# A change to a kernel

A Trainium2 kernel in Tile for eight cores. Each change is traced through the code before it is run; then its result is given, and at the end why.

## The inputs

From the reference program:

~~~python
kernel_name = 'mk_cond_resid_d4_seqx_r4_45e015'
~~~

The reference program's inputs, by name, type and shape, before any split over the cores:

~~~text
x: bfloat16 [2, 1024, 256]
cond_1024: bfloat16 [2, 256]
L0_cond_W_q: bfloat16 [256, 256]
L0_cond_b_q: bfloat16 [256]
L0_cond_W_kv: bfloat16 [256, 512]
L0_cond_b_kv: bfloat16 [512]
L0_cond_no_op_k: bfloat16 [1, 16, 1, 16]
L0_cond_no_op_v: bfloat16 [1, 16, 1, 16]
L0_cond_W_proj: bfloat16 [256, 256]
L0_cond_b_proj: bfloat16 [256]
L1_cond_router_w: bfloat16 [8, 256]
L1_cond_router_t_w: bfloat16 [8, 256]
L1_cond_router_bias: bfloat16 [8]
L1_cond_sw1: bfloat16 [512, 256]
L1_cond_sw3: bfloat16 [512, 256]
L1_cond_sw2: bfloat16 [256, 512]
L1_cond_rw1: bfloat16 [8, 128, 256]
L1_cond_rw2: bfloat16 [8, 256, 128]
L2_cond_weight_matrix: bfloat16 [512, 256]
L2_cond_W_proj: bfloat16 [256, 256]
L2_cond_b_proj: bfloat16 [256]
L3_cond_Wx: bfloat16 [256, 1024]
L3_cond_Wh: bfloat16 [256, 1024]
L3_cond_b: bfloat16 [1024]
~~~

## The kernel

This version passes the check below.

~~~python
import concourse.bass as bass
import concourse.tile as tile
from concourse import mybir
BF = mybir.dt.bfloat16
F32 = mybir.dt.float32
U32 = mybir.dt.uint32
AF = mybir.ActivationFunctionType
OP = mybir.AluOpType
NC = 8
S = 64
HALF = 2.0 ** -0.5
CUT = 15 * S + S // 2
EARLY = 16
def input_shard_spec():
    return {}
class Front:
    def __init__(self, tc, ins, pl, condT, ident_bf, banks):
        self.tc, self.nc, self.ins, self.pool, self.tiles = tc, tc.nc, ins, pl, {}
        self.condT, self.ident_bf = condT, ident_bf
        self.banks, self.turn = banks, 0
    def tile(self, shape, dt, name):
        if name not in self.tiles:
            self.tiles[name] = self.pool.tile(shape, dt, name=name)
        return self.tiles[name]
    def ps(self, shape, dt=F32, bank=None):
        if bank is None:
            bank = self.turn % 6
            self.turn += 1
        n = 1
        for d in shape[1:]:
            n *= d
        t = self.banks[bank]
        t = t[0:shape[0], 0:n] if dt == F32 else t[0:shape[0], 0:(n + 1) // 2].bitcast(dt)
        if len(shape) == 2:
            return t
        return t.rearrange("p (a b) -> p a b", b=shape[2])
    def load(self, Wh, xin, t0, sw):
        nc, ins = self.nc, self.ins
        def w(q, name, key, pat, **kw):
            ap = ins[key].rearrange(pat, **kw)
            t = self.tile(list(ap.shape), BF, name=name)
            q.dma_start(out=t[:], in_=ap)
            setattr(self, name, t)
        self.rows = self.tile([12, 128], BF, name="rows")
        self.crow = self.tile([2, 256], BF, name="crow")
        self.brow = self.tile([128, 1024], BF, name="brow")
        self.rb = self.tile([128, 8], BF, name="rb")
        for b in range(2):
            nc.scalar.dma_start(out=self.crow[b:b + 1, :], in_=ins["cond_1024"][bass.ds(1 - sw if b else sw, 1), :])
        self.load_x(xin, t0, sw)
        r0 = 0
        self.col = {}
        for k, n, q in [("L0_cond_b_kv", 4, nc.scalar), ("L0_cond_no_op_k", 2, nc.scalar), ("L0_cond_no_op_v", 2, nc.gpsimd),
                        ("L0_cond_b_q", 2, nc.gpsimd), ("L0_cond_b_proj", 2, nc.gpsimd)]:
            ap = ins[k].rearrange("(m p) -> m p", p=128) if "_b_" in k else ins[k].rearrange("a (m h) b d -> (a m b) (h d)", m=2)
            q.dma_start(out=self.rows[r0:r0 + n, :], in_=ap)
            self.col[k] = r0
            r0 += n
        w(nc.scalar, "Wkv", "L0_cond_W_kv", "(m p) n -> p m n", p=128)
        w(nc.sync, "Wq", "L0_cond_W_q", "(m p) n -> p m n", p=128)
        w(nc.sync, "Wpr", "L0_cond_W_proj", "(m p) n -> p m n", p=128)
        w(nc.gpsimd, "rtw", "L1_cond_router_w", "e d -> e d")
        w(nc.gpsimd, "rttw", "L1_cond_router_t_w", "e d -> e d")
        w(nc.sync, "sw1", "L1_cond_sw1", "(a p) d -> p a d", p=128)
        w(nc.sync, "sw3", "L1_cond_sw3", "(a p) d -> p a d", p=128)
        w(nc.sync, "rw1", "L1_cond_rw1", "e p d -> p e d")
        nc.gpsimd.dma_start(out=self.rb[:], in_=ins["L1_cond_router_bias"].rearrange("(o e) -> o e", o=1).to_broadcast([128, 8]))
        w(nc.gpsimd, "lrow", "L2_cond_b_proj", "(m p) -> m p", p=128)
        nc.vector.memset(self.brow[:], 0.0)
        nc.gpsimd.dma_start(out=self.brow[0:1, :], in_=ins["L3_cond_b"].rearrange("(o e) -> o e", o=1))
        w(nc.sync, "sw2", "L1_cond_sw2", "(a p) h -> p a h", p=128)
        self.rw2 = self.tile([128, 8, 2, 128], BF, name="rw2")
        nc.sync.dma_start(out=self.rw2[:], in_=ins["L1_cond_rw2"].rearrange("e (a p) h -> p e a h", p=128))
        w(nc.sync, "Wp2", "L2_cond_W_proj", "(m p) n -> p m n", p=128)
        w(nc.sync, "Wm", "L2_cond_weight_matrix", "(m p) n -> p m n", p=128)
        w(nc.sync, "Wx", "L3_cond_Wx", "(m p) n -> p m n", p=128)
        nc.sync.dma_start(out=Wh[:], in_=ins["L3_cond_Wh"].rearrange("(m p) n -> p m n", p=128))
    def load_x(self, xin, t0, sw=None):
        for b in range(2):
            rows = bass.ds(b, 1) if sw is None else bass.ds(1 - sw if b else sw, 1)
            self.nc.sync.dma_start(out=xin[S * b:S * b + S, :], in_=self.ins["x"][rows, bass.ds(t0, S), :].rearrange("a t d -> (a t) d"))
    def consts(self):
        nc = self.nc
        self.ident = ident = self.tile([128, 128], F32, name="ident")
        for t in (self.ident_bf, ident):
            nc.gpsimd.memset(t[:], 1.0)
            nc.gpsimd.affine_select(out=t[:], in_=t[:], pattern=[[-1, 128]], compare_op=OP.is_equal, fill=0.0, base=0, channel_multiplier=1)
        warm = self.tile([1, 2], F32, name="warm")
        nc.vector.memset(warm[:], 0.0)
        nc.scalar.activation(warm[:], warm[:], AF.Sigmoid)
        self.ones = self.tile([128, 128], BF, name="ones")
        nc.vector.memset(self.ones[:], 1.0)
        self.Kd = self.tile([128, 2, 2, 16], BF, name="Kd")
        self.Vd = self.tile([128, 2, 2, 16], BF, name="Vd")
        nc.vector.memset(self.Kd[:], 0.0)
        nc.vector.memset(self.Vd[:], 0.0)
    def consts2(self):
        nc = self.nc
        self.mask = mask = self.tile([128, 8], F32, name="mask")
        nc.gpsimd.memset(mask[:], 1.0)
        nc.gpsimd.affine_select(out=mask[:], in_=mask[:], pattern=[[-16, 8]], compare_op=OP.is_ge, fill=0.0, base=0, channel_multiplier=1)
        nc.gpsimd.affine_select(out=mask[:], in_=mask[:], pattern=[[16, 8]], compare_op=OP.is_ge, fill=0.0, base=15, channel_multiplier=-1)
        self.bsel = bsel = self.tile([2, 128], F32, name="bsel")
        nc.gpsimd.memset(bsel[:], 1.0)
        nc.gpsimd.affine_select(out=bsel[:], in_=bsel[:], pattern=[[1, 128]], compare_op=OP.is_ge, fill=0.0, base=0, channel_multiplier=-S)
        nc.gpsimd.affine_select(out=bsel[:], in_=bsel[:], pattern=[[-1, 128]], compare_op=OP.is_ge, fill=0.0, base=S - 1, channel_multiplier=S)
        self.sel8 = self.tile([8, 8, 128], BF, name="sel8")
        nc.gpsimd.tensor_copy(self.sel8[:], self.ident[0:8, 0:8].unsqueeze(2).to_broadcast([8, 8, 128]))
        self.iot = self.tile([128, 2, 8], F32, name="iot")
        nc.gpsimd.iota(self.iot[:], pattern=[[0, 2], [1, 8]], base=0, channel_multiplier=0, allow_small_or_imprecise_dtypes=True)
    def columns(self):
        nc, ib, condT = self.nc, self.ident_bf, self.condT
        ct = self.ps([128, 64], BF)
        for m in range(2):
            nc.tensor.transpose(ct[:, 24 + 2 * m:26 + 2 * m], self.crow[:, 128 * m:128 * m + 128], ib[0:2, 0:2])
        nc.tensor.transpose(ct[:, 0:12], self.rows[:], ib[0:12, 0:12])
        nc.vector.tensor_copy(condT[:], ct[:, 24:28].rearrange("p (m b) -> p m b", m=2))
        self.cols = self.tile([128, 12], F32, name="cols")
        nc.vector.tensor_copy(self.cols[:], ct[:, 0:12])
    def c(self, k, i, n=1):
        return self.cols[:, self.col[k] + i:self.col[k] + i + n]
    def keys(self):
        nc, condT = self.nc, self.condT
        kvp = self.ps([128, 4, 2])
        for j in range(4):
            for m in range(2):
                nc.tensor.matmul(kvp[:, j, :], lhsT=self.Wkv[:, m, 128 * j:128 * j + 128], rhs=condT[:, m, :], start=(m == 0), stop=(m == 1))
        kvd = self.tile([128, 4, 2], F32, name="kvd")
        off = self.tile([128, 4], F32, name="off")
        nc.vector.tensor_sub(off[:], self.c("L0_cond_b_kv", 0, 4), self.c("L0_cond_no_op_k", 0, 4))
        nc.vector.tensor_tensor(kvd[:], kvp[:], off[:].unsqueeze(2).to_broadcast([128, 4, 2]), OP.add)
        for m in range(2):
            nc.vector.tensor_tensor(self.Kd[:, :, m, 8 * m:8 * m + 8], self.mask[:].unsqueeze(1).to_broadcast([128, 2, 8]),
                                    kvd[:, m, :].unsqueeze(2).to_broadcast([128, 2, 8]), OP.mult)
        for m in range(2):
            nc.vector.tensor_tensor(self.Vd[:, :, m, 8 * m:8 * m + 8], self.mask[:].unsqueeze(1).to_broadcast([128, 2, 8]),
                                    kvd[:, 2 + m, :].unsqueeze(2).to_broadcast([128, 2, 8]), OP.mult)
        self.v0 = self.tile([128, 2], BF, name="v0")
        nc.vector.tensor_copy(self.v0[:], self.c("L0_cond_no_op_v", 0, 2))
    def values(self):
        nc = self.nc
        Wpr = self.Wpr
        self.PV = self.tile([16, 2, 256], BF, name="PV")
        pv = self.ps([16, 2, 256])
        for b in range(2):
            for m in range(2):
                nc.tensor.matmul(pv[:, b, :], lhsT=self.Vd[:, b, m, :], rhs=Wpr[:, m, :], start=(m == 0), stop=(m == 1))
        nc.vector.tensor_copy(self.PV[:], pv[:])
        oc = self.ps([128, 2])
        for j in range(2):
            for m in range(2):
                nc.tensor.matmul(oc[:, j:j + 1], lhsT=Wpr[:, m, 128 * j:128 * j + 128], rhs=self.v0[:, m:m + 1], start=(m == 0), stop=(m == 1))
        self.ocol = self.tile([128, 2], F32, name="ocol")
        nc.vector.tensor_tensor(self.ocol[:], oc[:], self.c("L0_cond_b_proj", 0, 2), OP.add)
    def utter(self):
        nc, condT = self.nc, self.condT
        up = self.ps([128, 2, 2])
        for j in range(2):
            for m in range(2):
                nc.tensor.matmul(up[:, j, :], lhsT=self.Wp2[:, m, 128 * j:128 * j + 128], rhs=condT[:, m, :], start=(m == 0), stop=(m == 1))
        lt = self.ps([128, 2], BF)
        nc.tensor.transpose(lt[:], self.lrow[:], self.ident_bf[0:2, 0:2])
        lcol = self.tile([128, 2], F32, name="lcol")
        nc.vector.tensor_copy(lcol[:], lt[:])
        u0 = self.tile([128, 2, 2], F32, name="u0")
        nc.vector.tensor_tensor(u0[:], up[:], lcol[:].unsqueeze(2).to_broadcast([128, 2, 2]), OP.add)
        ue = self.tile([128, 2, 2], F32, name="ue")
        nc.scalar.activation(ue[:], u0[:], AF.Erf, scale=HALF)
        self.uT = self.tile([128, 2, 2], BF, name="uT")
        nc.vector.scalar_tensor_tensor(self.uT[:], ue[:], 1.0, u0[:], OP.add, OP.mult)
    def utter2(self):
        nc = self.nc
        cu = self.ps([2, 256])
        for m in range(2):
            nc.tensor.matmul(cu[:], lhsT=self.uT[:, m, :], rhs=self.Wm[:, m, :], start=(m == 0), stop=(m == 1))
        self.cu = self.tile([2, 256], F32, name="cu")
        nc.vector.tensor_scalar(self.cu[:], cu[:], 0.5, None, OP.mult)
    def doubled(self):
        nc = self.nc
        self.brow2 = self.tile([128, 256], BF, name="brow2")
        self.Wx2 = self.tile([128, 2, 256], BF, name="Wx2")
        for d, a in ((self.brow2[:], self.brow[:, 768:1024]), (self.Wx2[:], self.Wx[:, :, 768:1024]), (self.Wh2, self.Wh[:, :, 768:1024])):
            nc.gpsimd.tensor_scalar(d, a, 2.0, None, OP.mult)
    def router_w(self):
        nc = self.nc
        rp = self.ps([128, 2, 16], BF)
        for m in range(2):
            nc.tensor.transpose(rp[:, m, 0:8], self.rtw[:, 128 * m:128 * m + 128], self.ident_bf[0:8, 0:8])
            nc.tensor.transpose(rp[:, m, 8:16], self.rttw[:, 128 * m:128 * m + 128], self.ident_bf[0:8, 0:8])
        self.rT = self.tile([128, 2, 8], F32, name="rT")
        rtT = self.tile([128, 2, 8], BF, name="rtT")
        nc.vector.tensor_copy(self.rT[:], rp[:, :, 0:8])
        nc.vector.tensor_copy(rtT[:], rp[:, :, 8:16])
        tp = self.ps([2, 8])
        for m in range(2):
            nc.tensor.matmul(tp[:], lhsT=self.condT[:, m, :], rhs=rtT[:, m, :], start=(m == 0), stop=(m == 1))
        self.tb = self.tile([2, 8], F32, name="tb")
        nc.vector.tensor_copy(self.tb[:], tp[:])
    def transposed(self, dst, blocks, eng):
        nc = self.nc
        p = self.ps([128, len(blocks), 128], BF)
        for i, blk in enumerate(blocks):
            nc.tensor.transpose(p[:, i, :], blk, self.ident_bf[:])
        if eng is nc.scalar:
            nc.scalar.copy(dst, p[:])
        else:
            eng.tensor_copy(dst, p[:])
    def fill(self, n, rhs):
        w = rhs.shape[-1]
        for _ in range(n):
            self.nc.tensor.matmul(self.junk[:, 8:8 + w], lhsT=self.ident_bf[:], rhs=rhs, start=True, stop=True, skip_group_check=True)
    def up_w(self):
        nc = self.nc
        self.s1T = self.tile([128, 8, 128], BF, name="s1T")
        self.s3T = self.tile([128, 8, 128], BF, name="s3T")
        self.transposed(self.s1T[:], [self.sw1[:, a, 128 * m:128 * m + 128] for a in range(4) for m in range(2)], nc.scalar)
        self.transposed(self.s3T[:], [self.sw3[:, a, 128 * m:128 * m + 128] for a in range(4) for m in range(2)], nc.vector)
    def up_w2(self):
        nc = self.nc
        self.r1T = self.tile([128, 16, 128], BF, name="r1T")
        for i in range(2):
            self.transposed(self.r1T[:, 8 * i:8 * i + 8], [self.rw1[:, e, 128 * m:128 * m + 128] for e in range(4 * i, 4 * i + 4) for m in range(2)],
                            nc.vector if i else nc.scalar)
    def down_s(self):
        nc = self.nc
        self.s2T = self.tile([128, 4, 256], BF, name="s2T")
        self.transposed(self.s2T[:].rearrange("p a (m d) -> p (a m) d", m=2), [self.sw2[:, m, 128 * a:128 * a + 128] for a in range(4) for m in range(2)], nc.scalar)
        self.r2T = self.tile([128, 8, 256], BF, name="r2T")
    def down_r(self, i):
        self.transposed(self.r2T[:, 4 * i:4 * i + 4, :].rearrange("h e (a d) -> h (e a) d", a=2),
                        [self.rw2[:, e, a, :] for e in range(4 * i, 4 * i + 4) for a in range(2)], self.nc.vector if i else self.nc.scalar)
    def run(self, xin, xz, x3t, first, xzs):
        nc, ib = self.nc, self.ident_bf
        def prep(f, *a):
            if first:
                f(*a)
        prep(self.columns)
        xp = self.ps([128, 2, 128], BF)
        for m in range(2):
            nc.tensor.transpose(xp[:, m, :], xin[:, 128 * m:128 * m + 128], ib[:])
        xTb = self.tile([128, 2, 128], BF, name="xTb")
        nc.vector.tensor_copy(xTb[:], xp[:])
        prep(self.keys)
        q = self.ps([128, 2, 128])
        for j in range(2):
            for m in range(2):
                nc.tensor.matmul(q[:, j, :], lhsT=self.Wq[:, m, 128 * j:128 * j + 128], rhs=xTb[:, m, :], start=(m == 0), stop=(m == 1))
        qT = self.tile([128, 2, 128], BF, name="qT")
        nc.scalar.activation(qT[:, 0, :], q[:, 0, :], AF.Identity, bias=self.c("L0_cond_b_q", 0))
        nc.vector.tensor_scalar(qT[:, 1, :], q[:, 1, :], self.c("L0_cond_b_q", 1), None, OP.add)
        sc = self.ps([16, 128])
        for b in range(2):
            for m in range(2):
                nc.tensor.matmul(sc[:, S * b:S * b + S], lhsT=self.Kd[:, b, m, :], rhs=qT[:, m, S * b:S * b + S], start=(m == 0), stop=(m == 1))
        w1 = self.tile([16, 128], BF, name="w1")
        nc.scalar.activation(w1[:], sc[:], AF.Sigmoid)
        prep(self.values)
        prep(self.router_w)
        prep(self.up_w)
        a = self.ps([128, 2, 128])
        for j in range(2):
            for b in range(2):
                nc.tensor.matmul(a[:, j, S * b:S * b + S], lhsT=self.PV[:, b, 128 * j:128 * j + 128], rhs=w1[:, S * b:S * b + S], start=True, stop=True)
        x1 = self.tile([128, 2, 128], F32, name="x1")
        x1b = self.tile([128, 2, 128], BF, name="x1b")
        for j in range(2):
            nc.vector.scalar_tensor_tensor(x1[:, j, :], a[:, j, :], self.ocol[:, j:j + 1], xTb[:, j, :], OP.add, OP.add)
        nc.scalar.copy(x1b[:], x1[:])
        lg = self.ps([128, 8])
        nc.tensor.matmul(lg[:], lhsT=self.bsel[:], rhs=self.tb[:], start=True, stop=False)
        for m in range(2):
            nc.tensor.matmul(lg[:], lhsT=x1[:, m, :], rhs=self.rT[:, m, :], start=False, stop=(m == 1))
        s = self.tile([128, 8], F32, name="s")
        nc.scalar.activation(s[:], lg[:], AF.Sigmoid)
        se = self.tile([128, 8], F32, name="se")
        nc.vector.tensor_add(se[:], s[:], self.rb[:])
        mx = self.tile([128, 8], F32, name="mx")
        ix = self.tile([128, 8], U32, name="ix")
        nc.vector.max(mx[:], se[:])
        nc.vector.max_index(ix[:], mx[:], se[:])
        ixf = self.tile([128, 2], F32, name="ixf")
        nc.vector.tensor_copy(ixf[:], ix[:, 0:2])
        oh = self.tile([128, 2, 8], F32, name="oh")
        nc.vector.tensor_tensor(oh[:], self.iot[:], ixf[:].unsqueeze(2).to_broadcast([128, 2, 8]), OP.is_equal)
        tk = self.tile([128, 8], F32, name="tk")
        nc.vector.tensor_add(tk[:], oh[:, 0, :], oh[:, 1, :])
        ssel = self.tile([128, 8], F32, name="ssel")
        den = self.tile([128, 4], F32, name="den")
        nc.vector.tensor_mul(ssel[:], s[:], tk[:])
        nc.vector.reduce_sum(den[:, 0:1], ssel[:], mybir.AxisListType.X)
        nc.vector.tensor_scalar(den[:, 1:2], den[:, 0:1], 1e-9, None, OP.add)
        nc.vector.tensor_scalar(den[:, 3:4], den[:, 0:1], 1e-9, None, OP.is_gt)
        nc.vector.reciprocal(den[:, 2:3], den[:, 1:2])
        g1 = self.tile([128, 8], F32, name="gl")
        gh = self.tile([128, 8], F32, name="gh")
        nc.vector.tensor_scalar(gh[:], tk[:], 0.5, None, OP.mult)
        nc.vector.scalar_tensor_tensor(g1[:], ssel[:], den[:, 2:3], gh[:], OP.mult, OP.subtract)
        comb = self.tile([128, 8], F32, name="comb")
        nc.vector.scalar_tensor_tensor(comb[:], g1[:], den[:, 3:4], gh[:], OP.mult, OP.add)
        prep(self.up_w2)
        u1, u3 = self.ps([128, 4, 128]), self.ps([128, 4, 128])
        for u, w in ((u1, "s1T"), (u3, "s3T")):
            for e in range(4):
                for m in range(2):
                    nc.tensor.matmul(u[:, e, :], lhsT=getattr(self, w)[:, 2 * e + m, :], rhs=x1b[:, m, :], start=(m == 0), stop=(m == 1))
        sg = self.tile([128, 4, 128], F32, name="sg")
        nc.scalar.activation(sg[:], u1[:], AF.Sigmoid)
        t1 = self.tile([128, 4, 128], F32, name="t1")
        nc.vector.tensor_mul(t1[:], sg[:], u1[:])
        hs = self.tile([128, 4, 128], BF, name="hs")
        nc.vector.tensor_mul(hs[:], t1[:], u3[:])
        prep(self.down_s)
        gs = []
        for i in range(2):
            r = self.ps([128, 4, 128])
            for e in range(4):
                for m in range(2):
                    nc.tensor.matmul(r[:, e, :], lhsT=self.r1T[:, 8 * i + 2 * e + m, :], rhs=x1b[:, m, :], start=(m == 0), stop=(m == 1))
            er = self.tile([128, 4, 128], F32, name=f"er{i}")
            nc.scalar.activation(er[:], r[:], AF.Erf, scale=HALF)
            g = self.tile([128, 4, 128], F32, name=f"g{i}")
            nc.vector.scalar_tensor_tensor(g[:], er[:], 1.0, r[:], OP.add, OP.mult)
            gs.append(g)
        cp = self.ps([8, 128])
        nc.tensor.transpose(cp[:], comb[:], self.ident[:])
        combT = self.tile([8, 128], BF, name="combT")
        nc.vector.tensor_scalar(combT[:], cp[:], 0.5, None, OP.mult)
        y = self.ps([128, 2, 128], bank=6)
        hr = self.tile([128, 8, 128], BF, name="hr")
        for i in range(2):
            cb = self.ps([128, 4, 128])
            for e in range(4):
                nc.tensor.matmul(cb[:, e, :], lhsT=self.sel8[:, 4 * i + e, :], rhs=combT[:], start=True, stop=True)
            nc.vector.tensor_mul(hr[:, 4 * i:4 * i + 4, :], gs[i][:], cb[:])
        for i in range(2):
            prep(self.down_r, i)
        prep(self.doubled)
        for j in range(2):
            for e in range(4):
                nc.tensor.matmul(y[:, j, :], lhsT=self.s2T[:, e, 128 * j:128 * j + 128], rhs=hs[:, e, :], start=(e == 0), stop=False)
            for e in range(8):
                nc.tensor.matmul(y[:, j, :], lhsT=self.r2T[:, e, 128 * j:128 * j + 128], rhs=hr[:, e, :], start=False, stop=(e == 7))
        prep(self.utter)
        prep(self.utter2)
        prep(self.fill, 2, hr[:].rearrange("p m n -> p (m n)")[:, 0:480])
        x2 = self.tile([128, 2, 128], F32, name="x2")
        x2b = self.tile([128, 2, 128], BF, name="x2b")
        nc.vector.scalar_tensor_tensor(x2b[:], y[:], 1.0 / 3.0, x1[:], OP.mult, OP.add)
        nc.vector.scalar_tensor_tensor(x2[:], y[:], 1.0 / 3.0, x1[:], OP.mult, OP.add)
        y2 = self.ps([128, 2, 128], bank=3)
        for j in range(2):
            nc.tensor.matmul(y2[:, j, :], lhsT=self.cu[:, 128 * j:128 * j + 128], rhs=self.bsel[:], start=(j == 0), stop=False, skip_group_check=True)
        zs = [self.ps([128, 4, 128], bank=k) for k in (4, 6)]
        halves = [(2, 0, 6, 3), (1, 7, 4, 5)]
        def blk(w, w2, j):
            return w2[..., 128 * j - 768:128 * j - 640] if j >= 6 else w[..., 128 * j:128 * j + 128]
        for z, js in zip(zs, halves):
            for i, j in enumerate(js):
                nc.tensor.matmul(z[:, i, :], lhsT=blk(self.brow, self.brow2, j), rhs=self.ones[:], start=(i == 0), stop=False, skip_group_check=True)
        for m in range(2):
            for j in range(2):
                nc.tensor.matmul(y2[:, j, :], lhsT=self.Wm[:, 2 + m, 128 * j:128 * j + 128], rhs=x2b[:, m, :], start=False, stop=(m == 1), skip_group_check=True)
        prep(self.fill, 3, x2b[:].rearrange("p m n -> p (m n)"))
        x3 = x3t.rearrange("p (m n) -> p m n", m=2)
        x3b = self.tile([128, 2, 128], BF, name="x3b")
        nc.vector.tensor_tensor(x3b[:], y2[:], x2[:], OP.add)
        nc.vector.tensor_tensor(x3, y2[:], x2[:], OP.add)
        for z, js in zip(zs, halves):
            for i, j in enumerate(js):
                for m in range(2):
                    nc.tensor.matmul(z[:, i, :], lhsT=blk(self.Wx[:, m, :], self.Wx2[:, m, :], j), rhs=x3b[:, m, :], start=False, stop=(m == 1), skip_group_check=True)
        if xzs is not None:
            dst = xzs.rearrange("p (t k) -> p k t", k=8)
            src = [z[:, :, 0:EARLY] for z in zs]
            nc.scalar.copy(dst[:, 0:4], src[0])
            nc.vector.tensor_copy(dst[:, 4:8], src[1])
        dst = xz.rearrange("p (t k b) -> p k b t", k=8, b=2)
        src = [z[:].rearrange("p k (b t) -> p k b t", b=2) for z in zs]
        nc.scalar.copy(dst[:, 0:4], src[0])
        nc.vector.tensor_copy(dst[:, 4:8], src[1])
        prep(self.fill, 3, x3b[:].rearrange("p m n -> p (m n)"))
def kernel(tc: tile.TileContext, ins: dict, outs: list) -> None:
    nc = tc.nc
    out = outs[0]
    pid = nc.partition_id()
    sw = (((pid + 6) & 7) + 1) >> 3
    with tc.sbuf_pool(name="sb", bufs=1) as sb, tc.sbuf_pool(name="pl", bufs=1) as pl, tc.psum_pool(name="pz", bufs=1) as pz:
        spare = pz.tile([128, 512], F32, name="spare")
        Wh = sb.tile([128, 2, 1024], BF, name="Wh")
        Wh2 = sb.tile([128, 2, 256], BF, name="Wh2")
        ident_bf = sb.tile([128, 128], BF, name="ident_bf")
        condT = sb.tile([128, 2, 2], BF, name="condT")
        xza = sb.tile([128, S * 16], BF, name="xza")
        xzs = sb.tile([128, EARLY * 8], BF, name="xzs")
        x3a = sb.tile([128, 256], F32, name="x3a")
        xzb = sb.tile([128, 2 * S * 16], BF, name="xzb")
        x3b = sb.tile([128, 2 * 256], F32, name="x3b")
        exza = sb.tile([128, NC, S * 16], BF, name="exza")
        ex3a = sb.tile([128, NC, 256], F32, name="ex3a")
        exzb = sb.tile([128, NC, 2 * S * 16], BF, name="exzb")
        ex3b = sb.tile([128, NC, 512], F32, name="ex3b")
        banks = [pz.tile([128, 512], F32, name=f"bank{i}") for i in range(7)]
        L = Lstm(nc, tc, sb, banks, spare, Wh, Wh2, ident_bf, condT, xzs)
        fr = Front(tc, ins, pl, condT, ident_bf, banks)
        fr.junk, fr.Wh, fr.Wh2 = spare, Wh, Wh2[:]
        xin = sb.tile([128, 256], BF, name="xin")
        fr.consts()
        fr.load(Wh, xin, ((pid * 7) >> 3) * S, sw)
        fr.consts2()
        nc.gpsimd.memset(xzb[:], 0.0)
        nc.gpsimd.memset(x3b[:], 0.0)
        with tc.If(pid > 2):
            xi = pl.tile([128, 256], BF, name="xi")
            for q in range(2):
                fr.load_x(xi, pid * (2 * S) + q * S)
                fr.run(xi, xzb[:, S * 16 * q:S * 16 * (q + 1)], x3b[:, 256 * q:256 * q + 256], q == 0, None)
        fr.run(xin, xza[:], x3a[:], True, xzs[:])
        nc.gpsimd.tensor_copy(L.xz0[:], xza[:].rearrange("p (f b) -> p f b", b=2)[:, :, 0])
        nc.gpsimd.tensor_copy(L.x3[:, 0], x3a[:].rearrange("p (m b t) -> p m b t", m=2, b=2)[:, :, 0, :])
        nc.gpsimd.memset(L.ots[:], 0.0)
        nc.gpsimd.memset(L.sx[:], 0.0)
        nc.gpsimd.memset(L.sy[:], 0.0)
        idle = sb.tile([128, 2 * S * 16], BF, name="idle")
        for _ in range(2):
            nc.gpsimd.tensor_copy(idle[:].rearrange("p (r f) -> p r f", r=2), xza[:].unsqueeze(1).to_broadcast([128, 2, S * 16]))
        xzg = sb.tile([128, S * 16], BF, name="xzg")
        nc.gpsimd.tensor_copy(xzg[:], idle[:, 0:S * 16])
        def own(dst, src):
            nc.gpsimd.tensor_copy(dst, src.rearrange("p r (f b) -> p r f b", b=2)[:, :, :, bass.ds(sw, 1)].rearrange("p r f b -> p r (f b)"))
        def own3(dst, src):
            nc.gpsimd.tensor_copy(dst, src.rearrange("p r (m b t) -> p (r m) b t", m=2, b=2)[:, :, bass.ds(sw, 1), :].rearrange("p r b t -> p r (b t)"))
        gather(tc, [(exza, xzg), (ex3a, x3a)])
        own(L.xz1[:], exza[:, 2:3, :])
        own(L.xz2[:], exza[:, 3:7, :])
        own3(L.x3[:, 1:6].rearrange("p r m t -> p (r m) t"), ex3a[:, 2:7, :])
        gather(tc, [(exzb, xzb), (ex3b, x3b)])
        own(L.xz3[:], exzb[:, 3:8, :].rearrange("p r (q f) -> p (r q) f", q=2))
        own3(L.x3[:, 6:16].rearrange("p r m t -> p (r m) t"), ex3b[:, 3:8, :].rearrange("p r (q f) -> p (r q) f", q=2))
        with tc.If(pid < 2, preferred_fallthrough_block=True):
            L.run(0, CUT)
        exo = exzb[:, :, 0:7 * 256]
        exx = sb.tile([128, NC, 128], BF, name="exx")
        exy = sb.tile([128, NC, 128], BF, name="exy")
        gather(tc, [(exo, L.ots), (exx, L.sx)])
        for b in range(2):
            nc.sync.dma_start(out=out[b, 0:896, :].rearrange("(j p) f -> p j f", p=128), in_=exo[:, b, :].rearrange("p (j f) -> p j f", j=7))
        with tc.If(pid < 2, preferred_fallthrough_block=True):
            L.run(CUT, 16 * S)
            nc.vector.tensor_tensor(L.sy[:].rearrange("p (m t) -> p m t", m=2), L.hist[:, :, 960:1024], L.x3[:, 15], OP.add)
        gather(tc, [(exy, L.sy)])
        for i, ex in enumerate((exx, exy)):
            pt = banks[i][0:64, :].bitcast(BF)
            for b in range(2):
                for m in range(2):
                    nc.tensor.transpose(pt[:, 256 * b + 128 * m:256 * b + 128 * m + 128], ex[:, b, 64 * m:64 * m + 64], ident_bf[:])
            ot = sb.tile([64, 512], BF, name=f"ot{i}")
            nc.vector.tensor_copy(ot[:], pt[:, 0:512])
            nc.sync.dma_start(out=out[:, 896 + 64 * i:960 + 64 * i, :].rearrange("b t f -> t b f"), in_=ot[:].rearrange("t (b f) -> t b f", b=2))
def gather(tc, pairs):
    with tc.collective(replica_groups=[list(range(NC))], shared_outs=[d[:] for d, _ in pairs], sems=1) as cc:
        (recv,) = cc.sems
        n = 0
        for d, m in pairs:
            n += cc.remote_dma_broadcast_einops(d[:], m[:], remote_sem=recv, repeat="R p f -> S p R f")
        cc.wait_inc(recv, n, acquire=[d[:] for d, _ in pairs])
class Lstm:
    def __init__(self, nc, tc, sb, banks, spare, Wh, Wh2, ident_bf, condT, xzs):
        self.nc, self.tc, self.Wh, self.Wh2, self.ident_bf, self.condT, self.xzs = nc, tc, Wh, Wh2, ident_bf, condT, xzs
        self.Z, self.T, self.E, self.op = banks[0:3], [banks[5], spare], banks[3:5], banks[6]
        self.hist = sb.tile([128, 2, 16 * S], BF, name="hist")
        self.R = [sb.tile([128, 10], F32, name=f"R{k}") for k in range(2)]
        self.O = [sb.tile([128, 2], F32, name=f"O{i}") for i in range(2)]
        self.prod = sb.tile([128, 2, 4], F32, name="prod")
        self.xz0 = sb.tile([128, 512], BF, name="xz0")
        self.xz1 = sb.tile([128, 1, 512], BF, name="xz1")
        self.xz2 = sb.tile([128, 4, 512], BF, name="xz2")
        self.xz3 = sb.tile([128, 10, 512], BF, name="xz3")
        self.x3 = sb.tile([128, 16, 2, S], F32, name="x3o")
        self.ss = sb.tile([128, 2, 2, S], BF, name="ss")
        self.ots = sb.tile([128, 7 * 256], BF, name="ots")
        self.sx = sb.tile([128, 2 * S], BF, name="sx")
        self.sy = sb.tile([128, 2 * S], BF, name="sy")
        for k in range(2):
            nc.vector.memset(self.R[k][:], 0.0)
            nc.vector.memset(self.R[k][:, 9:10], -0.5)
    def gate_in(self, T):
        if T < EARLY:
            return self.xzs[:, 8 * T:8 * T + 8]
        g, t = divmod(T, S)
        src = self.xz0[:] if g == 0 else self.xz1[:, 0] if g == 1 else self.xz2[:, g - 2] if g < 6 else self.xz3[:, g - 6]
        return src[:, 8 * t:8 * t + 8]
    def run(self, T0, T1):
        nc, Z, R, E, op, hist = self.nc, self.Z, self.R, self.E, self.op, self.hist
        Wh, ident_bf = self.Wh, self.ident_bf
        GE = "sem-ge"
        FL = 440
        cols = [256, 0, None, 512]
        sP, sA, sD, sO, sQ, sU = [self.tc.alloc_semaphore(f"{c}{T0}") for c in "PADOQU"]
        sS = [self.tc.alloc_semaphore(f"S{k}{T0}") for k in range(2)]
        n = T1 - T0
        nq = nu = 0
        dn = {}
        with self.tc.tile_critical(done=dn):
            def xz_mm(t):
                src = self.gate_in(T0 + t)
                for q, (a, b) in enumerate(((0, 3), (3, 6), (6, 8))):
                    mm = nc.tensor.matmul(Z[q][:, 0:b - a], lhsT=ident_bf[:], rhs=src[:, a:b], start=True, stop=False, skip_group_check=True)
                    if t:
                        mm.wait_op(sA, 3 * (t - 1) + 1, GE)
            def fill(wait=None):
                mm = nc.tensor.matmul(op[:, 0:FL], lhsT=ident_bf[:], rhs=Wh[:, 0, 0:FL], start=True, stop=True, skip_group_check=True)
                if wait:
                    mm.wait_op(sQ, wait, GE)
            xz_mm(0)
            fresh = False
            first = True
            orders = []
            for x in (1, 2):
                orders.append([(0, 0, 0), (0, 0, 1), (0, 0, 2)] + [(0, 1, g) for g in range(x)] + [(1, 0, 0), (1, 0, 1), (1, 0, 2)]
                              + [(0, 1, g) for g in range(x, 3)] + [(1, 1, 0), (1, 1, 1), (1, 1, 2), (0, 0, 3), (1, 0, 3), (0, 1, 3), (1, 1, 3)])
            for t in range(n):
                T = T0 + t
                os = self.O[T % 2]
                order = orders[T % 2]
                m1 = 4 + T % 2
                for i, (m, k, g) in enumerate(order):
                    h = self.condT[:, m, 0:1] if T == 0 else hist[:, m, T - 1:T]
                    w = self.Wh2[:, m, 128 * k:128 * k + 128] if g == 2 else Wh[:, m, cols[g] + 128 * k:cols[g] + 128 * k + 128]
                    dst = Z[2][:, k:k + 1] if g == 3 else Z[k][:, g:g + 1]
                    mm = nc.tensor.matmul(dst, lhsT=w, rhs=h, start=False, stop=(m == 1), skip_group_check=True)
                    if t and i in (0, m1):
                        mm.wait_op(sD, 4 * (t - 1) + (4 if i else 3), GE)
                    if i in (m1 + 2, 11, 15):
                        mm.then_inc(sP, 1)
                ob = T > 2 * S and T % (2 * S) == S // 2
                fill(nq if fresh else None)
                fresh = False
                fill()
                if not ob:
                    fill()
                else:
                    opb = op[:, 0:128].bitcast(BF)
                    for m in range(2):
                        tr = nc.tensor.transpose(opb[:, 128 * m:128 * m + 128], self.ss[:, m].rearrange("p k t -> p (k t)"), ident_bf[:])
                        if m == 0:
                            tr.wait_op(sU, nu, GE)
                    tr.then_inc(sO, 1)
                if t + 1 < n:
                    xz_mm(t + 1)
                for k in range(2):
                    nc.scalar.activation(R[k][:, 1:4], Z[k][:, 0:3], AF.Sigmoid).wait_op(sP, 3 * t + k + 1, GE).then_inc(sS[k], 1)
                nc.scalar.activation(os[:], Z[2][:, 0:2], AF.Sigmoid).wait_op(sP, 3 * t + 3, GE).then_inc(sA, 1)
                for k in range(2):
                    nc.scalar.activation(self.T[k][:, 0:1], E[k][:, 0:1], AF.Tanh, scale=2.0).wait_op(sD, 4 * t + 1 + k, GE).then_inc(sA, 1)
                for k in range(2):
                    nc.vector.tensor_tensor_reduce(self.prod[:, k, :].rearrange("p (a b) -> p a b", a=2),
                                                   R[k][:, 1:3].unsqueeze(1).to_broadcast([128, 2, 2]),
                                                   R[k][:, 0:10:3].rearrange("p (a b) -> p a b", a=2),
                                                   1.0, 0.0, OP.mult, OP.add, accum_out=E[k][:, 0:1]).wait_op(sS[k], 2 * t + 1, GE).then_inc(sD, 1)
                for k in range(2):
                    nc.vector.tensor_mul(hist[:, k, T:T + 1], os[:, k:k + 1], self.T[k][:, 0:1]).wait_op(sA, 3 * t + 2 + k, GE).then_inc(sD, 1)
                for k in range(2):
                    nc.vector.tensor_copy(R[k][:, 0:1], E[k][:, 0:1]).then_inc(sS[k], 1)
                j = T // (2 * S) - 1
                if T > 2 * S and T % (2 * S) == S // 4:
                    nu += 1
                    nc.vector.tensor_tensor(self.ss[:].rearrange("p m k t -> p k m t"), hist[:, :, 2 * S * j:2 * S * (j + 1)].rearrange("p m (k t) -> p k m t", k=2),
                                            self.x3[:, 2 * j:2 * j + 2], OP.add).then_inc(sU, 1)
                if ob:
                    nq += 1
                    fresh = True
                    nc.vector.tensor_copy(self.ots[:, 256 * j:256 * j + 256], opb).wait_op(sO, nq, GE).then_inc(sQ, 1)
                if T == 15 * S + S // 4:
                    nu += 1
                    nc.vector.tensor_tensor(self.sx[:].rearrange("p (m t) -> p m t", m=2), hist[:, :, 14 * S:15 * S], self.x3[:, 14], OP.add).then_inc(sU, 1)
            early = T0 == 0
            dn[(sP, 3 * n)] = [op[:], ident_bf[:], Wh[:], self.Wh2[:], self.xz3[:]] + ([self.condT[:], self.xzs[:], self.xz0[:], self.xz1[:], self.xz2[:]] if early else [])
            dn[(sA, 3 * n)] = [z[:] for z in Z]
            dn[(sD, 4 * n)] = [hist[:], self.T[0][:], self.T[1][:], self.O[0][:], self.O[1][:], self.prod[:]]
            for k in range(2):
                dn[(sS[k], 2 * n)] = [R[k][:], E[k][:]]
            dn[(sO, nq)] = []
            dn[(sQ, nq)] = [self.ots[:]] if early else []
            dn[(sU, nu)] = [self.ss[:], self.sx[:], self.x3[:]] if early else []
~~~

## The check

Each version is built for the chip and then run in the instruction-level simulator with its race detector on. The run must end, and the outputs must be finite and agree with the reference within bounds. A version can fail by a data race, a semaphore race, a deadlock, NaN or inf, wrong values, a read of memory that it has not written, or a refusal by the build. The simulator fills memory that was never written with NaN and refuses most reads of bytes that still belong to an earlier tile. Tile gives a tile its slot at its first write; tiles of one tag take their slots in the order in which the code first writes them, while other ready work may be reordered; a deadlock over slots is found when the kernel is built.

## Change 1, to the kernel above

~~~diff
--- before.py
+++ after.py
@@ -56,7 +56,7 @@
             q.dma_start(out=self.rows[r0:r0 + n, :], in_=ap)
             self.col[k] = r0
             r0 += n
-        w(nc.scalar, "Wkv", "L0_cond_W_kv", "(m p) n -> p m n", p=128)
+        w(nc.sync, "Wkv", "L0_cond_W_kv", "(m p) n -> p m n", p=128)
         w(nc.sync, "Wq", "L0_cond_W_q", "(m p) n -> p m n", p=128)
         w(nc.sync, "Wpr", "L0_cond_W_proj", "(m p) n -> p m n", p=128)
         w(nc.gpsimd, "rtw", "L1_cond_router_w", "e d -> e d")
@@ -85,6 +85,10 @@
         for t in (self.ident_bf, ident):
             nc.gpsimd.memset(t[:], 1.0)
             nc.gpsimd.affine_select(out=t[:], in_=t[:], pattern=[[-1, 128]], compare_op=OP.is_equal, fill=0.0, base=0, channel_multiplier=1)
+        self.mask = mask = self.tile([128, 8], F32, name="mask")
+        nc.gpsimd.memset(mask[:], 1.0)
+        nc.gpsimd.affine_select(out=mask[:], in_=mask[:], pattern=[[-16, 8]], compare_op=OP.is_ge, fill=0.0, base=0, channel_multiplier=1)
+        nc.gpsimd.affine_select(out=mask[:], in_=mask[:], pattern=[[16, 8]], compare_op=OP.is_ge, fill=0.0, base=15, channel_multiplier=-1)
         warm = self.tile([1, 2], F32, name="warm")
         nc.vector.memset(warm[:], 0.0)
         nc.scalar.activation(warm[:], warm[:], AF.Sigmoid)
@@ -96,10 +100,6 @@
         nc.vector.memset(self.Vd[:], 0.0)
     def consts2(self):
         nc = self.nc
-        self.mask = mask = self.tile([128, 8], F32, name="mask")
-        nc.gpsimd.memset(mask[:], 1.0)
-        nc.gpsimd.affine_select(out=mask[:], in_=mask[:], pattern=[[-16, 8]], compare_op=OP.is_ge, fill=0.0, base=0, channel_multiplier=1)
-        nc.gpsimd.affine_select(out=mask[:], in_=mask[:], pattern=[[16, 8]], compare_op=OP.is_ge, fill=0.0, base=15, channel_multiplier=-1)
         self.bsel = bsel = self.tile([2, 128], F32, name="bsel")
         nc.gpsimd.memset(bsel[:], 1.0)
         nc.gpsimd.affine_select(out=bsel[:], in_=bsel[:], pattern=[[1, 128]], compare_op=OP.is_ge, fill=0.0, base=0, channel_multiplier=-S)
@@ -228,7 +228,7 @@
         self.r2T = self.tile([128, 8, 256], BF, name="r2T")
     def down_r(self, i):
         self.transposed(self.r2T[:, 4 * i:4 * i + 4, :].rearrange("h e (a d) -> h (e a) d", a=2),
-                        [self.rw2[:, e, a, :] for e in range(4 * i, 4 * i + 4) for a in range(2)], self.nc.vector if i else self.nc.scalar)
+                        [self.rw2[:, e, a, :] for e in range(4 * i, 4 * i + 4) for a in range(2)], self.nc.scalar)
     def run(self, xin, xz, x3t, first, xzs):
         nc, ib = self.nc, self.ident_bf
         def prep(f, *a):
@@ -308,7 +308,7 @@
         t1 = self.tile([128, 4, 128], F32, name="t1")
         nc.vector.tensor_mul(t1[:], sg[:], u1[:])
         hs = self.tile([128, 4, 128], BF, name="hs")
-        nc.vector.tensor_mul(hs[:], t1[:], u3[:])
+        nc.gpsimd.tensor_mul(hs[:], t1[:], u3[:])
         prep(self.down_s)
         gs = []
         for i in range(2):
@@ -342,7 +342,6 @@
                 nc.tensor.matmul(y[:, j, :], lhsT=self.r2T[:, e, 128 * j:128 * j + 128], rhs=hr[:, e, :], start=False, stop=(e == 7))
         prep(self.utter)
         prep(self.utter2)
-        prep(self.fill, 2, hr[:].rearrange("p m n -> p (m n)")[:, 0:480])
         x2 = self.tile([128, 2, 128], F32, name="x2")
         x2b = self.tile([128, 2, 128], BF, name="x2b")
         nc.vector.scalar_tensor_tensor(x2b[:], y[:], 1.0 / 3.0, x1[:], OP.mult, OP.add)
@@ -449,13 +448,12 @@
             nc.vector.tensor_tensor(L.sy[:].rearrange("p (m t) -> p m t", m=2), L.hist[:, :, 960:1024], L.x3[:, 15], OP.add)
         gather(tc, [(exy, L.sy)])
         for i, ex in enumerate((exx, exy)):
-            pt = banks[i][0:64, :].bitcast(BF)
-            for b in range(2):
-                for m in range(2):
-                    nc.tensor.transpose(pt[:, 256 * b + 128 * m:256 * b + 128 * m + 128], ex[:, b, 64 * m:64 * m + 64], ident_bf[:])
-            ot = sb.tile([64, 512], BF, name=f"ot{i}")
-            nc.vector.tensor_copy(ot[:], pt[:, 0:512])
-            nc.sync.dma_start(out=out[:, 896 + 64 * i:960 + 64 * i, :].rearrange("b t f -> t b f"), in_=ot[:].rearrange("t (b f) -> t b f", b=2))
+            pt = banks[i][:, 0:128].bitcast(BF)
+            for m in range(2):
+                nc.tensor.transpose(pt[:, 128 * m:128 * m + 128], ex[:, 0:2, 64 * m:64 * m + 64], ident_bf[:])
+            ot = sb.tile([128, 256], BF, name=f"ot{i}")
+            nc.vector.tensor_copy(ot[:], pt[:])
+            nc.sync.dma_start(out=out[:, 896 + 64 * i:960 + 64 * i, :], in_=ot[:])
 def gather(tc, pairs):
     with tc.collective(replica_groups=[list(range(NC))], shared_outs=[d[:] for d, _ in pairs], sems=1) as cc:
         (recv,) = cc.sems
~~~

### Trace

1. The hunks, in order.
- H1: the load of `Wkv` moves from `nc.scalar` to `nc.sync`. It touches tile `Wkv` in pool `pl`.
- H2 and H3: the `mask` tile ([128, 8] F32) and its three GpSimd writes move from `consts2` to `consts`.
- H4: in `down_r`, the PSUM evacuation for `i == 1` moves from VectorE to ScalarE. It touches `r2T[:, 4:8, :]` and one rotating bank.
- H5: `nc.vector.tensor_mul(hs[:], t1[:], u3[:])` becomes `nc.gpsimd.tensor_mul(hs[:], t1[:], u3[:])`. It touches `hs`, `t1`, `u3`.
- H6: the two `fill` matmuls into `spare` that read `hr` are removed.
- H7: the output tail. `pt` becomes `banks[i][:, 0:128].bitcast(BF)`, two transposes replace four, `ot` becomes [128, 256], and the store changes shape.

2. H1. The helper `w` builds `t = self.tile(list(ap.shape), BF, name=name)` and calls `q.dma_start(out=t[:], in_=ap)`. Does the queue change alter what the DMA may do? The Trainium skill's page "DMA: Bandwidth & Descriptors" states that DMAs from SP and from ACT are both HWDGE, and that a cast during a DMA needs SWDGE. The old line issued this load from ScalarE, also HWDGE, so it carried no cast, and SP has the same abilities. The first reader is the matmul in `keys`, `lhsT=self.Wkv[:, m, 128 * j:128 * j + 128]`, outside any `tile_critical`, where Tile tracks the read after the DMA write. The load now sits between `load_x` and `Wq` on the sync queue; none of those waits on `Wkv`, so no cycle forms.

3. H2 and H3. Is `mask` still written before its first read? `kernel` calls `fr.consts()`, `fr.load(...)`, `fr.consts2()`, then the runs. The only reader is `keys`: `self.mask[:].unsqueeze(1).to_broadcast([128, 2, 8])`, reached through `prep(self.keys)` in `run`. The writes `nc.gpsimd.memset(mask[:], 1.0)` and the two `affine_select` lines are moved with the same text and depend on nothing that `load` produces. Their new neighbours on GpSimd are the `ident` writes, a different tile. Each is partition-local on one tile, and Tile orders them by their accesses. `consts2` never reads its local `mask` afterwards: `bsel`, `sel8`, `iot` use other names.

4. H4. `transposed` takes `p = self.ps([128, 8, 128], BF)`: n = 1024, so `t[0:128, 0:512].bitcast(BF)`, 2 KiB, one full bank. With `eng is nc.scalar` it runs `nc.scalar.copy(dst, p[:])`, a PSUM read into SBUF `r2T`. ScalarE may read PSUM. For `i = 0` the destination is `r2T[:, 0:4, :]`, for `i = 1` it is `r2T[:, 4:8, :]`, both viewed as [128, 8, 128], the shape of `p`. The number of `ps` calls is unchanged, so the bank rotation `self.turn % 6` stays where it was.

5. H5. Where does each operand live? `hs = self.tile([128, 4, 128], BF, name="hs")` and `t1 = self.tile([128, 4, 128], F32, name="t1")` come from pool `pl`, an SBUF pool. The third comes from `u1, u3 = self.ps([128, 4, 128]), self.ps([128, 4, 128])`. `ps` takes `t = self.banks[bank]`, slices `t[0:128, 0:512]` for F32 and rearranges it to [128, 4, 128]. The banks are `pz.tile([128, 512], F32, name=f"bank{i}")` with `pz` from `tc.psum_pool`. `u3` is also the destination of `nc.tensor.matmul(u[:, e, :], ...)` for `w == "s3T"`, e = 0..3, m = 0..1, and a matmul writes only PSUM.
Is there a copy of `u3` into SBUF before the multiply? Between the matmuls and the changed line stand only `nc.scalar.activation(sg[:], u1[:], AF.Sigmoid)` and `nc.vector.tensor_mul(t1[:], sg[:], u1[:])`; both read `u1`, and neither rebinds `u3`. So the second input of the GpSimd multiply is a PSUM bank.
The Trainium skill's page "PSUM — Partial Sum Buffer" states that GpSimd has no read and no write port on PSUM, and that any GpSimd instruction with a PSUM operand is rejected by the verifier of the compiler back end. The engine is named explicitly, not through `nc.any`, so nothing reroutes it.
Is the line reached? It is not wrapped in `prep`, so every `run` traces it: twice under `tc.If(pid > 2)` (q = 0, 1) and once in `fr.run(xin, xza[:], x3a[:], True, xzs[:])`. Three illegal instructions stand in the program, and the build meets them before any simulation.

6. H6. `fill` writes `self.junk[:, 8:8 + w]`, columns 8..488 of `spare`, with `start=True`. It calls no `ps`, so `turn` is unaffected, and it carries no explicit semaphore; only the waits Tile derived on `hr` and `spare` go with it. Does a reader need those bytes? `Lstm` uses `self.T[1] = spare` only at `[:, 0:1]`, written by the Tanh activation before `nc.vector.tensor_mul(hist[:, k, T:T + 1], os[:, k:k + 1], self.T[k][:, 0:1])` reads it. Columns 8 and up have no reader.

7. H7. `pt` is 128 fp32 columns viewed as [128, 256] BF in bank 0 (i = 0) or bank 1 (i = 1). For m = 0 the input `ex[:, 0:2, 0:64]` holds 2 × 64 = 128 elements per partition, ordered (b, t); the output `pt[:, 0:128]` receives partition 64b + t and column p. For m = 1 the input is `ex[:, 0:2, 64:128]`, the output `pt[:, 128:256]`. The old code placed the same value at row t, column 256b + 128m + p, so feature 128m + p of batch b, time t agrees. The outputs start on 4-byte boundaries with even length, the form in which a bf16 transpose lands correctly. All 256 columns are written before `nc.vector.tensor_copy(ot[:], pt[:])`. `exx` and `exy` rows 0 and 1 are written by the two gathers before this loop.
The store pairs `ot[:]`, [128, 256], with `out[:, 896:960, :]` or `out[:, 960:1024, :]`, [2, 64, 256]: 32768 elements on each side, in the order (b, t, f). Whether the builder accepts a three-dimensional input to `transpose` with a gap between its rows, or a DMA whose two sides differ in rank, the Trainium skill does not say. Either objection would also come at build time.

8. Weighing. H1 to H4 and H6 keep every read behind its write and every operand legal. H7 keeps the values in place and leaves two open questions, both about what the build accepts. H5 puts the PSUM view `u3[:]` on GpSimd on every call of `run`, independent of schedule and data. This fault is certain and comes first, since no simulation follows a refused build. The forecast is a refusal by the build at `nc.gpsimd.tensor_mul(hs[:], t1[:], u3[:])`.

Verdict before the run: the build refuses it (chance of passing: 2 in 100).

### Result

The version was refused by the build.

~~~text
ValueError: I-392 (InstTensorTensor): ins[1], tensor 'bank4_128', is in PSUM, which the Pool engine (nc.gpsimd) cannot read or write, and the compiler refuses it. Issue this instruction on nc.vector or nc.scalar, or give it a tensor in SBUF
~~~

## Trying a fix

Step 5 found this fault: the message's `ins[1]` is `u3[:]`, a view of the PSUM tile `bank4`, read by `nc.gpsimd.tensor_mul(hs[:], t1[:], u3[:])`, and Pool reaches no PSUM. One repair is to put this one multiply on an engine that reads PSUM; VectorE takes one PSUM input beside `t1`.

~~~diff
--- before.py
+++ after.py
@@ -309,5 +309,5 @@
         nc.vector.tensor_mul(t1[:], sg[:], u1[:])
         hs = self.tile([128, 4, 128], BF, name="hs")
-        nc.gpsimd.tensor_mul(hs[:], t1[:], u3[:])
+        nc.vector.tensor_mul(hs[:], t1[:], u3[:])
         prep(self.down_s)
         gs = []
~~~

The multiply returns to VectorE with `t1` in SBUF and `u3` in PSUM, the form that passed before, and no other line of the change gives GpSimd a bank. The risk is a second refusal that this one hid: the transpose whose input `ex[:, 0:2, 64 * m:64 * m + 64]` has three dimensions, or the store of `ot[:]` at [128, 256] against `out` at [2, 64, 256]. The values agree, so acceptance by the build decides. Chance of passing: 66 in 100.

The patched version was refused by the build.

~~~text
AssertionError: matmul: the stationary operand (lhsT) lowers to [[1024, 128], [128, 2], [1, 64]], which must be a [K, M] pattern with exactly one free dimension (got 3 dims including the partition dim); slice or rearrange lhsT so its free dims merge (the compiler back end: "RHS AP can only have one free dimension")
~~~

### A second try, on top of the first

The first fault is gone; the run now shows one it hid, in the output tail. `nc.tensor.transpose` takes `ex[:, 0:2, 64 * m:64 * m + 64]` as its stationary operand. `ex` is [128, 8, 128], so a partition row is 1024 elements, the two b rows lie 128 apart and each gives 64: the message's [[1024, 128], [128, 2], [1, 64]]. 128 is not 64, so the free dimensions cannot merge. The rewritten tail brought this in; the old one sliced one b. The repair has to supply 128 adjacent columns in (b, t) order per m. A copy into an SBUF tile ordered (m, b, t) does that and keeps two transposes. The store leaves its own doubt: `ot[:]` is [128, 256] against [2, 64, 256], whose b and t cannot merge in `out`; one store per b gives equal shapes.

~~~diff
--- before.py
+++ after.py
@@ -450,9 +450,12 @@
         for i, ex in enumerate((exx, exy)):
             pt = banks[i][:, 0:128].bitcast(BF)
-            for m in range(2):
-                nc.tensor.transpose(pt[:, 128 * m:128 * m + 128], ex[:, 0:2, 64 * m:64 * m + 64], ident_bf[:])
+            et = sb.tile([128, 256], BF, name=f"et{i}")
+            nc.vector.tensor_copy(et[:].rearrange("p (m b t) -> p m b t", m=2, b=2), ex[:, 0:2, :].rearrange("p b (m t) -> p m b t", m=2))
+            for m in range(2):
+                nc.tensor.transpose(pt[:, 128 * m:128 * m + 128], et[:, 128 * m:128 * m + 128], ident_bf[:])
             ot = sb.tile([128, 256], BF, name=f"ot{i}")
             nc.vector.tensor_copy(ot[:], pt[:])
-            nc.sync.dma_start(out=out[:, 896 + 64 * i:960 + 64 * i, :], in_=ot[:])
+            for b in range(2):
+                nc.sync.dma_start(out=out[b, 896 + 64 * i:960 + 64 * i, :], in_=ot[64 * b:64 * b + 64, :])
 def gather(tc, pairs):
     with tc.collective(replica_groups=[list(range(NC))], shared_outs=[d[:] for d, _ in pairs], sems=1) as cc:
~~~

Each transpose now reads one run of 128 columns and puts (b, t) on partitions 64b + t; both stores pair [64, 256] with [64, 256]. The copy waits for the gather because it reads `exx` or `exy`. Two `et` and two `ot` tiles of 512 bytes per partition equal the old two `ot` of 1024, so space does not grow. What remains is a fault elsewhere that the refusals hid; the other hunks hold in the trace. Chance of passing: 88 in 100.

The patched version passed the check.

The run confirms the multiply on VectorE and a stationary operand with one free dimension; it was not run on a chip. The patch cures both faults. It gives up the GpSimd multiply and the direct transpose from `ex`. Copying `u3` to SBUF could keep the former. The second try says that the repair has to supply 128 adjacent columns per m; that serves only to keep two transposes, since the original tail, with one transpose per b and m, also meets the rule. "space does not grow" holds against the original kernel; against the failing version the `et` tiles add 1024 bytes per partition. No run tested whether the single store would be refused.

## Why change 1 failed

GpSimd can neither read nor write PSUM, and the compiler refuses such an instruction. The message states it, and the Trainium skill's page "PSUM — Partial Sum Buffer" agrees. Before the change VectorE, which may read PSUM, held the multiply, and only `u3` lay there, within that page's limit of one PSUM tensor input per VectorE instruction.

The second run showed a second rule, stated by its message: the stationary operand of a matmul outside `perf_mode=DoubleRow`, and so the input of a TensorE transpose, must have exactly one free dimension once the free dims that can merge have merged. A slice over two rows of `ex` that takes only part of each leaves a gap and keeps two. The original tail transposed `ex[:, b, 64 * m:64 * m + 64]`, a single run, and so kept to the rule.

On a chip. The build refuses this version, so no program exists and nothing reaches a chip.

The trace in hindsight. Step 5 decided the first refusal: it followed `u3` through `ps` to the pool `pz`, found no copy into SBUF, and applied the rule that GpSimd has no PSUM access. Step 7 raised the doubt that became the second: the three-dimensional `transpose` input with a gap between its rows. The run after the first try settled it as a refusal. Its other doubt, a store whose sides differ in rank, stays open, since the patched version stores each b with equal shapes. The moves of `Wkv` and `mask`, the ScalarE evacuation in `down_r` and the removed `fill` remain in the patched version, which passed as a whole.

To carry over. When a change moves an instruction to `nc.gpsimd`, follow every operand back to the pool that allocated it, including views returned by a helper such as `ps`; one PSUM operand is enough for the build to refuse the kernel. When a change gives a matmul outside `perf_mode=DoubleRow` a new stationary operand or a transpose a new input, check that its free dimensions merge into a single run: the step between rows must equal the row length taken times the inner step.
